# A change to a kernel

A Trainium2 kernel in raw Bass. Each change is traced through the code before it is run; then its result is given, and at the end why.

## The inputs

From the reference program:

~~~python
kernel_name = 'mk_flamingo_gated_d2_seqx_r8_3b70f5'
~~~

The reference program's inputs, by name, type and shape:

~~~text
x: float32 [32, 128, 128]
ctx_1024: float32 [32, 128, 128]
g_xattn: float32 [2]
g_ffn: float32 [2]
L0_xattn_ifgate_w: float32 [16, 384]
L0_xattn_ifgate_b: float32 [16]
L0_xattn_outnorm_w: float32 [128]
L0_ffn_W1: float32 [512, 128]
L0_ffn_b1: float32 [512]
L0_ffn_W2: float32 [128, 512]
L0_ffn_b2: float32 [128]
L1_ffn_gate_weight: float32 [8, 128]
L1_ffn_w1: float32 [8, 512, 128]
L1_ffn_b1: float32 [8, 512]
L1_ffn_w2: float32 [8, 128, 512]
L1_ffn_b2: float32 [8, 128]
~~~

## The kernel

This version passes the check below. Parts that the changes do not touch are left out, as marked.

~~~python
import math
from contextlib import ExitStack
import concourse.bass as bass
import concourse.mybir as mybir
F32 = mybir.dt.float32
BF16 = mybir.dt.bfloat16
I16 = mybir.dt.int16
I32 = mybir.dt.int32
U32 = mybir.dt.uint32
ALU = mybir.AluOpType
ACT = mybir.ActivationFunctionType
AX = mybir.AxisListType.X
P = 128
B = 32
D = 128
NH, DH = 8, 16
HID = 512
NC = HID // P
E = 8
G4 = B // 4
# ... lines 21 to 24 left out
LN_EPS, NORM_EPS, BACKEND_EPS = 1e-5, 1e-6, 5e-5
# ... lines 26 to 39 left out
LN_R = math.log(RADIX)
UP_W, DIAG_W, MEET_W = 1.079, 0.5395, 1.5
SLACK = 0.41
# ... lines 43 to 53 stand in the diff
            return stack.enter_context(nc.sbuf_tensor(name, shape, dt))
        def sem(name):
            return stack.enter_context(nc.semaphore(name))
        xs = sb("xs", [P, B, D])
        cs = sb("cs", [P, B, D])
        xn_w1 = sb("xn_w1", [P, B * D])
        kT_w2 = sb("kT_w2", [P, B * D])
        A = sb("A", [P, 16384])
# ... lines 62 to 64 left out
        PS = stack.enter_context(nc.psum_tensor("PS", [P, 8, 512], F32))
# ... lines 66 to 107 left out
        path = Bm[:, 0:4096].rearrange("p (b j) -> p b j", b=B)
        x4 = A[:, 0:4096].rearrange("p (b d) -> p b d", b=B)
        x4h = A[:, 4096:6144].bitcast(BF16)
        x4l = A[:, 6144:8192].bitcast(BF16)
        x4f = Bm[:, 8192:12288].rearrange("p (g t) -> p g t", g=G4)
# ... lines 113 to 115 left out
        w1h = xn_w1[:, 0:2048].bitcast(BF16).rearrange("p (e c t) -> p e c t", e=E, c=NC)
# ... lines 117 to 119 left out
        identf = sb("identf", [P, P])
# ... lines 121 to 123 left out
        iota2 = sb("iota2", [P, P])
# ... lines 125 to 132 left out
        pm = sb("pm", [P, 16])
        hneg = sb("hneg", [P, 8])
        hpos = sb("hpos", [P, 8])
        cst = sb("cst", [P, 8])
        bns = sb("bns", [P, B, 6])
        lnt = sb("lnt", [P, 8, B])
# ... lines 139 to 148 left out
        small_t = sb("small_t", [P, 92])
# ... lines 150 to 169 left out
        pathm = Bm[:, 4096:8192].rearrange("p (b j) -> p b j", b=B)
        hmm = sb("hmm", [P, 2, B])
        selw = A[:, 16000:16384].bitcast(BF16).rearrange("p (k n) -> p k n", k=3)
        eT = sb("eT", [P, 2, B])
        ec = sb("ec", [P, B])
# ... lines 175 to 186 left out
        cand, digit, base = seli[:, 4:7], seli[:, 8:11], seli[:, 12:15]
        ykept = Bm[:, 0:NS * 4096]
# ... lines 189 to 195 stand in the diff
            "out_cleared", "ld_ready", "sc_ready", "exp_done", "prod_done", "av_done", "ot_kept", "o_turned", "o_kept",
            "gain_ready", "norm_step", "onto_step", "osq_done", "osum_done", "root_step", "roots_ready", "weighted", "x2_ready",
            "mm_ready", "mm_turned", "mm_global", "mm_spread", "scale_ready", "x_scaled", "xq_ready",
            "xq_turned", "xqT_kept", "aw_in", "w_scaled", "wq_ready", "wq_turned", "wq_kept",
# ... lines 200 to 208 stand in the diff
        ctx_in = [sem(f"ctx_in{c}") for c in range(4)]
        raw_in = [sem(f"raw_in{c}") for c in range(4)]
        rows_in = x_in + ctx_in[:1]
        def bank(n, a=0, b=512):
            return PS[:, n, a:b]
        def bankb(n):
            return PS[:, n, 0:256].bitcast(BF16)
# ... lines 216 to 221 stand in the diff
            return (av_res if left else av)[:, :, 0:4]
        def flat(v, w):
# ... lines 224 to 230 left out
        def rep(ap, n):
            return ap.unsqueeze(1).to_broadcast([ap.shape[0], n, ap.shape[1]])
# ... lines 233 to 238 left out
        def spread_out(f):
            return f.rearrange("p (n j) -> p n j", j=4).unsqueeze(3).to_broadcast([P, 8, 4, DH])
        def last(ap, n):
            return ap.unsqueeze(2).to_broadcast([ap.shape[0], ap.shape[1], n])
# ... lines 243 to 254 left out
        def _(sp):
# ... lines 256 to 260 left out
            for c in range(4):
                sp.dma_start(xs[:, 8 * c:8 * c + 8], x[8 * c:8 * c + 8].rearrange("b t d -> t b d")).then_inc(x_in[c], 16)
                sp.dma_start(cs[:, 8 * c:8 * c + 8], ctx_[8 * c:8 * c + 8].rearrange("b t d -> t b d")).then_inc(ctx_in[c], 16)
                if c == 0:
                    for dst, src in small:
                        sp.dma_start(dst, src).then_inc(S["small_in"], 16)
            sp.wait_ge(S["consts_made"], 1)
            for copy in range(3):
                for k in range(4):
                    r = 32 * copy + 8 * k
                    sp.dma_start(b2blk[r:r + 8, k, :], m_b2).then_inc(S["b2_in"], 16)
# ... lines 272 to 288 left out
            for k, blk in enumerate([*range(NS, 3 * NS), *range(NS)]):
                sp.wait_ge(S["bias_added"], k + 1)
# ... lines 291 to 296 left out
        def _(pool):
            steps = [0]
            def link(ins):
                steps[0] += 1
                ins.then_inc(S["pool_step"], 1)
                pool.wait_ge(S["pool_step"], steps[0])
# ... lines 303 to 316 left out
            pool.affine_select(out=neg[:], in_=neg[:], compare_op=ALU.is_ge, fill=-BIG, base=0, pattern=line, channel_multiplier=-1).then_inc(S["consts_made"], 1)
            pool.wait_ge(S["consts_made"], 1)
            pool.tensor_copy(negs[0:64], neg[64:128]).then_inc(S["mask_swapped"], 1)
            pool.wait_ge(S["mask_swapped"], 1)
            pool.tensor_copy(negs[64:128], neg[0:64]).then_inc(S["mask_swapped"], 1)
            pool.wait_ge(S["mask_swapped"], 2)
            pool.wait_ge(S["consts_made"], 1)
# ... lines 324 to 357 left out
            link(pool.tensor_copy(less, identf[:]))
# ... lines 359 to 375 left out
            pool.memset(rr[:, 0:1], BIG)
            pool.memset(rt[0:HALF, 0, 0:1], 0.0).then_inc(S["rt_ready"], 1)
# ... lines 378 to 416 stand in the diff
                    for c in range(NC):
                        low(blk, e, c)
            b2f = b2blk[:].rearrange("p k d -> p (k d)")
            pool.wait_ge(S["b2_in"], 16 * 12)
            link(pool.tensor_copy(b2parts, b2f))
            pool.tensor_tensor(b2parts[64:96], b2f[64:96], b2parts[64:96], ALU.subtract).then_inc(S["b2_split"], 1)
        @block.scalar
        def _(act):
            steps = [0]
            def link(ins):
                steps[0] += 1
                ins.then_inc(S["act_step"], 1)
                act.wait_ge(S["act_step"], steps[0])
            def ln(n, halves=(0, 1)):
                for h in halves:
                    act.wait_ge(S["bn_done"], 2 * n + h + 1)
                    if n == 1 and h == 0:
                        w = slice(16 * h, 16 * h + 16)
                        link(act.activation(lnt[:, 5, w], lnt[:, 4, w], ACT.Ln, bias=cst[:, 0:1]))
                        act.activation(lnt[:, 7, w], lnt[:, 5, w], ACT.Exp, scale=-0.5).then_inc(S["ln_sqrt"], 1)
                        continue
                    act.activation(lnt[:, 5, 16 * h:16 * h + 16], lnt[:, 4, 16 * h:16 * h + 16], ACT.Sqrt, bias=cst[:, 0:1]).then_inc(S["ln_sqrt"], 1)
            act.sem_inc(S["h_gelu"], 4)
            act.preload_act_table_set("sqrt_and_others")
            def keep_ctx(g):
                act.wait_ge(S["c_turned"], g + 1)
                act.activation(kT[:, 512 * g:512 * g + 512], bank(2 + g % 2), ACT.Copy).then_inc(S["k_kept"], 1)
# ... lines 444 to 448 left out
            def keep_sums(n):
                act.wait_ge(S["gates_summed"], n + 1)
                act.activation(sums[:, n], bank(4 + n), ACT.Copy).then_inc(S["gates_kept"], 1)
# ... lines 452 to 466 left out
            act.wait_ge(S["small_in"], 16 * 9)
            act.activation(tg[:], tgr[:], ACT.Tanh).then_inc(S["tg_ready"], 1)
# ... lines 469 to 474 left out
            act.activation(nlf, nlf, ACT.Ln, bias=cst[:, 3:4]).then_inc(S["nlf_ready"], 1)
# ... lines 476 to 479 left out
            def cut(r, w, j):
# ... lines 481 to 486 left out
                act.activation(flat(side(av_cut, j), w), flat(rows_of(j, r == 1), w), ACT.Copy).then_inc(S["cut_done"], 1)
            def last_part(j):
                act.wait_ge(S["left_over"], 4 * j + 3)
                act.activation(flat(side(av_part, j), 0), flat(rows_of(j, True), 0), ACT.Identity, scale=pm[:, 4:5]).then_inc(S["part_ready"], 1)
# ... lines 491 to 498 left out
            act.activation(wtmp[:, HID:2 * HID], w2n, ACT.Identity, scale=qs[:, 3:4], bias=cst[:, 2:3]).then_inc(S["w_scaled"], 1)
# ... lines 500 to 504 left out
            def keep_turned(b):
# ... lines 506 to 508 left out
                act.activation(ot[:, b % 2].rearrange("p m t -> p (m t)"), bank(6, 0, 2 * P), ACT.Copy).then_inc(S["ot_kept"], 1)
            def keep(b):
# ... lines 511 to 514 left out
                act.activation(oall[:, b % 16, :].rearrange("p (j w) -> p j w", j=NH), own, ACT.Copy).then_inc(S["o_kept"], 1)
# ... lines 516 to 520 left out
            def roots(m):
                act.wait_ge(S["osum_done"], m + 1)
                f = lambda k: fin[:, k, 32 * m:32 * m + 32]
                if m == G4 - 1:
                    act.activation(f(0), f(1), ACT.Sqrt).then_inc(S["roots_ready"], 1)
# ... lines 526 to 529 left out
            for b in range(B):
                weights_exp(b, 0)
                weights_exp(b, 1)
                if b == 5:
                    act.wait_ge(S["power_ready"], 1)
                    act.activation(pwf[:], iota2[:], ACT.Exp, scale=0.5 * LN_R, bias=cst[:, 4:5]).then_inc(S["powers_made"], 1)
                    act.activation(pwh[:], iota2[:, 0:QC], ACT.Exp, scale=0.5 * LN_R, bias=pm[:, 10:11]).then_inc(S["powers_made"], 1)
# ... lines 537 to 563 left out
            for n in range(2):
                act.wait_ge(S["wq_turned"], n + 1)
                dst = w1q if n == 0 else w2q.rearrange("p c d -> p (c d)")
                act.activation(dst, bankb(5 + n), ACT.Copy).then_inc(S["wq_kept"], 1)
            act.activation(gwarm, cst[:, 0:1], ACT.Gelu)
            def scale_x(c):
# ... lines 570 to 572 left out
                act.activation(xqi[:, w], xn_w1[:, w], ACT.Copy, scale=qs[:, 8:9]).then_inc(S["x_scaled"], 1)
# ... lines 574 to 576 left out
            def keep_xqT(nb):
                act.wait_ge(S["xq_turned"], nb + 1)
                act.activation(xqT[:, 512 * nb:512 * nb + 512], bankb(nb % 2), ACT.Copy).then_inc(S["xqT_kept"], 1)
            def move_keys(nb):
# ... lines 581 to 584 left out
                act.activation(own[:, :, 1, ::-1], less_first[:, :, 1], ACT.Identity, bias=identf[:, 0:1]).then_inc(S["k_moved"], 1)
            keep_xqT(0)
            for nb in range(G4):
                if nb + 1 < G4:
                    keep_xqT(nb + 1)
                for c in range(NC):
                    act.wait_ge(S["ffn1_done"], NC * nb + c + 1)
                    act.activation(hid[:, c, 512 * nb:512 * nb + 512], bank(2 + c), ACT.Gelu, scale=qs[:, 12:13],
                                   bias=small_t[:, 80 + c:81 + c]).then_inc(S["gelu_done"], 1)
# ... lines 594 to 600 left out
            act.activation(aa[:], bank(6, 0, B), ACT.Copy).then_inc(S["csq_done"], 1)
            act.preload_act_table_set("sqrt_and_others")
            act.wait_ge(S["scale_ready"], 3)
            for nb in range(G4):
                part = (slice(2 if nb < 2 else 0, NC), slice(512 * nb, 512 * nb + 512))
                act.activation(hqi[:, *part], hid[:, *part], ACT.Copy, scale=qs[:, 16:17]).then_inc(S["h_scaled"], 1)
            ln(2, (0,))
            def keep_x3(g):
# ... lines 609 to 611 left out
                act.activation(xT2[:, g % 2, :], bank(g % 2), ACT.Copy, scale=-2.0).then_inc(S["x3T_kept"], 1)
            def root_distances(g):
                act.wait_ge(S["dsq_ready"], g + 1)
                own = slice(4 * g, 4 * g + 4)
                act.activation(rooted[0:HALF, own], dsq[0:HALF, own], ACT.Sqrt).then_inc(S["rooted_done"], 1)
                act.activation(rooted[HALF:P, own, ::-1], dsq[HALF:P, own], ACT.Sqrt).then_inc(S["rooted_done"], 1)
# ... lines 618 to 625 left out
            def pass_edges(e):
                s0, s1 = EACH * e, min(EACH * e + EACH, NSTEP - LAG)
                act.wait_ge(S["row_done"], s1)
                act.activation(rt[HALF:P, s0 + LAG + 1:s1 + LAG + 1, 0], rt[0:HALF, s0 + 1:s1 + 1, QC], ACT.Copy).then_inc(S["edge_kept"], 1)
            def move_codes(m):
                s0 = LAG + MOVE * m
                act.wait_ge(S["code_step"], 2 * (s0 + MOVE))
                act.activation(kb[0:HALF, MOVE * m:MOVE * m + MOVE, QC:P], kb[HALF:P, s0:s0 + MOVE, 0:QC], ACT.Copy).then_inc(S["w_moved"], 1)
# ... lines 634 to 639 left out
            act.activation(zt[:, 0:HALF], PS[0:HALF, 0, 0:HALF], ACT.Copy).then_inc(S["meet_kept"], 1)
            move_codes(MOVES - 2)
            act.wait_ge(S["meet_turned"], 2)
            act.activation(zt[:, HALF:P], PS[0:HALF, 1, 0:HALF], ACT.Copy).then_inc(S["meet_kept"], 1)
            move_codes(MOVES - 1)
            act.wait_ge(S["crossed"], 1)
            act.activation(ee[B:2 * B, HALF:HALF + 1], crossing[:, 3:4], ACT.Copy, scale=MEET_W).then_inc(S["enter_ready"], 1)
            def high(n):
                act.wait_ge(S["raw_turned"], n + 1)
                act.activation(weights(n)[0][:, n % E], four(bank(4 + n % 4)), ACT.Copy).then_inc(S["raw_kept"], 1)
            def rest(n):
                act.wait_ge(S["w_left"], n + 1)
                act.activation(weights(n)[1][:, n % E], four(bank(4 + n % 4)), ACT.Copy).then_inc(S["w_split"], 1)
            for n in range(2 * E + 1):
                if n < 2 * E:
# ... lines 655 to 675 stand in the diff
                    act.wait_ge(S["h_ready"], blk * (E * NC) + (e * NC + c + 1))
                    b1 = small_t[:, 48 + e * NC + c:49 + e * NC + c]
                    act.activation(hf[:, e % 2, c, :], bank(c), ACT.Gelu_apprx_tanh, bias=b1).then_inc(S["h_gelu"], 1)
# ... lines 679 to 700 stand in the diff
                for e in range(1, E):
                    gelu(blk, e)
                    keep_y(blk, e - 1)
                gelu(blk + 1, 0)
                keep_y(blk, E - 1)
            for e in range(1, E):
                gelu(NS, e)
                if e == 1:
                    act.wait_ge(S["gt_turned"], 1)
                    act.activation(gpT, bias_bank_b[0:96], ACT.Copy).then_inc(S["gt_kept"], 1)
                elif e <= 5:
                    for g in (2 * e - 4, 2 * e - 3):
                        act.wait_ge(S["gb_done"], g + 1)
                        act.activation(gbias[:, 512 * g:512 * g + 512], bank(6 + g % 2), ACT.Copy).then_inc(S["gb_kept"], 1)
            with act.Fori(NS + 1, G4) as blk:
                for e in range(E):
                    gelu(blk, e)
        @block.vector
        def _(dve):
            steps = [0]
            def link(ins):
                steps[0] += 1
                ins.then_inc(S["dve_step"], 1)
                dve.wait_ge(S["dve_step"], steps[0])
            def ts(out, a, s1, s2, op0, op1=ALU.bypass):
                return dve.tensor_scalar(out, a, s1, s2, op0, op1)
            def ln_stats(n, h):
# ... lines 728 to 735 left out
                dve.scalar_tensor_tensor(out=t(4), in0=t(2), scalar=1.0 / D, in1=t(6), op0=ALU.mult, op1=ALU.add).then_inc(S["bn_done"], 1)
            def ln_scales(n, h):
                w = slice(16 * h, 16 * h + 16)
                dve.wait_ge(S["ln_sqrt"], 2 * n + h + 1)
# ... lines 740 to 767 left out
            def spread(n):
                dve.wait_ge(S["mm_turned"], n + 1)
                link(dve.tensor_reduce(gq[0:2, 0:1], PS[0:2, 7, 0:P], AX, ALU.max))
                ts(gq[0:2, 2:4], identf[0:2, 0:2], gq[0:2, 0:1], None, ALU.mult).then_inc(S["mm_global"], 1)
# ... lines 772 to 783 left out
            dve.sem_inc(S["y_added"], 2)
# ... lines 785 to 788 left out
            dve.wait_ge(S["consts_made"], 1)
# ... lines 790 to 802 left out
            ts(pm[:, 10:11], pidx[:, 4:5], QC * LN_R, (0.5 - HALF) * LN_R + math.log(DIAG_W), ALU.mult, ALU.add).then_inc(S["power_ready"], 1)
# ... lines 804 to 816 left out
            for h in range(2):
# ... lines 818 to 822 left out
                if h == 0:
                    dve.wait_ge(S["small_turned"], 1)
                    link(dve.tensor_copy(small_t[:, 0:92], bank(6, 0, 92)))
                    dve.tensor_copy(gw[:, 0, 0:16], small_t[:, 0:16])
                    dve.tensor_tensor(gw[:, 1, 0:16], small_t[:, 16:32], small_t[:, 32:48], ALU.add).then_inc(S["small_kept"], 1)
                ln_scales(0, h)
                ln_apply(h, xs, xn)
            dve.wait_ge(S["small_kept"], 1)
# ... lines 831 to 851 left out
            dve.reciprocal(qs[:, 2:4], qs[:, 0:2]).then_inc(S["scale_ready"], 1)
# ... lines 853 to 939 left out
            for b in range(B):
# ... lines 941 to 951 left out
                if b == 0:
                    ts(wqb, wtmp, MAGIC, None, ALU.subtract).then_inc(S["wq_ready"], 1)
# ... lines 954 to 1008 left out
            first = xn_w1[:, 0:512]
# ... lines 1010 to 1132 left out
            meet(dve.scalar_tensor_tensor(out=m64, in0=tot, scalar=crossing[:, 0:1], in1=pwf[0:B], op0=ALU.is_le, op1=ALU.mult,
                                          accum_out=crossing[:, 1:2]), 5)
            dve.reciprocal(crossing[:, 3:4], crossing[:, 1:2]).then_inc(S["crossed"], 1)
            meet(dve.scalar_tensor_tensor(out=u64, in0=tot, scalar=crossing[:, 0:1], in1=w64, op0=ALU.is_le, op1=ALU.mult,
# ... lines 1137 to 1141 left out
            for i in reversed(range(HALF)):
                dve.scalar_tensor_tensor(out=rowm[:], in0=pwf[0:2 * B], scalar=ee[:, i + 1:i + 2], in1=kb[0:2 * B, i],
                                         op0=ALU.is_le, op1=ALU.mult, accum_out=ee[:, i:i + 1]).then_inc(S["track_done"], 1)
                dve.wait_ge(S["track_done"], HALF - i)
            dve.wait_ge(S["e_turned"], 1)
            ts(et, PS[0:HALF, 0, 0:P].bitcast(I32), LOG_A, LOG_B, ALU.mult, ALU.add).then_inc(S["track_logged"], 1)
            dve.wait_ge(S["e_turned"], 2)
            ends = bank(3, 0, 2 * B).rearrange("p (w b) -> p w b", w=2)
            link(dve.tensor_copy(eT[:, 0, :], ends[:, 0]))
            link(dve.tensor_tensor(ec[:], eT[:, 0, :], ends[:, 1], ALU.add))
            link(dve.tensor_tensor(eT[:, 1, :], eT[:, 0, :], ends[:, 1], ALU.subtract))
# ... lines 1153 to 1162 stand in the diff
                                         op0=ALU.mult, op1=ALU.add).then_inc(S["expanded_added"], 1)
            def stats(g):
                dve.wait_ge(S["expanded_added"], g + 1)
                for b in range(4 * g, 4 * g + 4):
# ... lines 1167 to 1173 stand in the diff
                link(dve.tensor_tensor(t(2), bns[:, w, 2], bns[:, w, 5], ALU.add))
                ts(t(3), t(0), -0.5, None, ALU.mult)
                link(dve.scalar_tensor_tensor(out=t(6), in0=t(1), scalar=0.25, in1=t(1), op0=ALU.mult, op1=ALU.mult))
                link(dve.scalar_tensor_tensor(out=t(4), in0=t(2), scalar=1.0 / D, in1=t(6), op0=ALU.mult, op1=ALU.add))
                link(ts(t(4), t(4), LN_EPS, None, ALU.add))
                ts(t(6), t(4), -0.5, None, ALU.mult)
                link(ts(t(7).bitcast(I32), t(4).bitcast(I32), -0.5, 1597463007.0, ALU.mult, ALU.add))
                for _ in range(3):
                    link(dve.tensor_tensor(t(5), t(7), t(7), ALU.mult))
# ... lines 1183 to 1225 stand in the diff
                dve.memset(digit[:, k:k + 1], k + 1)
            link(dve.memset(cand, 0))
            def count(k):
                return dve.tensor_scalar(selw[:, k, :], lgf, cand[:, k:k + 1].bitcast(F32), None, ALU.is_lt, ALU.add, accum_out=sel[:, k:k + 1])
            digits = lambda n: 3 if 0 < n < ROUNDS - 1 else 1
            def start_counts(n):
                for k in range(digits(n)):
                    ins = count(k)
                ins.then_inc(S["count_ready"], 1)
            def next_base(n):
                w = digits(n)
                return dve.scalar_tensor_tensor(out=base[:, 0:w], in0=digit[:, 0:w], scalar=SHIFT[n], in1=key.to_broadcast([P, w]),
                                                op0=ALU.logical_shift_left, op1=ALU.bitwise_xor)
            def round_end(n):
                w = digits(n)
                if n == 0:
                    dve.wait_ge(S["count_all"], 1)
# ... lines 1243 to 1249 left out
                dve.wait_ge(S["count_all"], n + 1)
# ... lines 1251 to 1256 left out
            def gates():
# ... lines 1258 to 1262 left out
                dve.tensor_tensor(gparts[:, :, 32:64], by_group, gparts[:, :, 0:32], ALU.subtract).then_inc(S["gl_ready"], 1)
# ... lines 1264 to 1266 left out
            def low_parts(blk, e):
                for c in range(NC):
                    dve.wait_ge(S["h_gelu"], blk * (E * NC) + (e * NC + c + 5))
                    dve.tensor_tensor(hl[:, e % 2, c, :], hf[:, e % 2, c, :], hh[:, e % 2, c, :], ALU.subtract).then_inc(S["h_low_dve"], 1)
# ... lines 1271 to 1279 left out
            def late_sum(j, e):
                for k in range(4):
                    if e:
                        dve.wait_ge(S["late_added"], j * (4 * E) + (4 * (e - 1) + k + 1))
# ... lines 1284 to 1286 left out
                    dve.scalar_tensor_tensor(out=row, in0=kept, scalar=gate, in1=row,
                                             op0=ALU.mult, op1=ALU.add).then_inc(S["late_added"], 1)
            def bias_sum(blk):
                rows = slice(512 * blk, 512 * blk + 512) if isinstance(blk, int) else bass.ds(blk * 512, 512)
                row = xs[:].rearrange("p b d -> p (b d)")[:, rows]
                dve.tensor_tensor(row, row, gbias[:, rows], ALU.add).then_inc(S["bias_added"], 1)
# ... lines 1293 to 1298 left out
            with dve.Fori(0, NS) as j:
                for half in range(2):
# ... lines 1301 to 1306 left out
                    dve.wait_ge(S["gb_kept"], G4)
                    dve.wait_ge(S["y_added"], blk * E + (E + 2))
                    bias_sum(blk)
            dve.wait_ge(S["late_added"], 4 * E * NS)
            for blk in range(NS):
                bias_sum(blk)
            for blk in range(3 * NS, G4):
                bias_sum(blk)
                dve.wait_ge(S["bias_added"], blk + 1)
# ... lines 1316 to 1322 left out
        def _(pe):
# ... lines 1324 to 1326 left out
            def spread(n):
                pe.wait_ge(S["mm_ready"], n + 1)
                pe.transpose(PS[0:2, 7, 0:P], mm[:, 0:2], identf[:]).then_inc(S["mm_turned"], 1)
                pe.wait_ge(S["mm_global"], n + 1)
                pe.matmul(bank(7, P, P + 2), ones[0:2, :], gq[0:2, 2:4], start=True, stop=True).then_inc(S["mm_spread"], 1)
            pe.sem_inc(S["y_ready"], 2)
            pe.wait_ge(S["consts_made"], 1)
            pe.wait_ge(S["small_in"], 16 * 9)
# ... lines 1335 to 1338 left out
            pe.transpose(bank(6, 84, 92), gw_n, identf[0:8, 0:8]).then_inc(S["small_turned"], 1)
# ... lines 1340 to 1354 left out
            def ctx_sums(n):
                pe.wait_ge(S["small_kept"], 1)
# ... lines 1357 to 1412 left out
            pe.wait_ge(S["mask_swapped"], 2)
# ... lines 1414 to 1538 left out
            for q in range(2):
                rows = slice(HALF * q, HALF * q + HALF)
                pe.wait_ge(S["row_done"], HALF + LAG * q)
                pe.transpose(PS[0:HALF, q, 0:HALF], rt[rows, HALF + LAG * q, 1:RTW], identf[rows, rows]).then_inc(S["meet_turned"], 1)
# ... lines 1543 to 1547 left out
            def turn_weights(n):
# ... lines 1549 to 1551 left out
                for c in range(NC):
                    ins = pe.matmul(bank(4 + n % 4, P * c, P * c + P), wraw[:, n % 4, P * c:P * c + P], identf[:],
# ... lines 1554 to 1564 left out
            pe.wait_ge(S["track_done"], HALF)
            pe.transpose(PS[0:HALF, 0, 0:HALF], ee[:, 1:HALF + 1], identf[0:2 * B, 0:2 * B])
            pe.transpose(PS[0:HALF, 0, HALF:P], ee[:, 0:HALF], identf[0:2 * B, 0:2 * B]).then_inc(S["e_turned"], 1)
            pe.wait_ge(S["track_logged"], 1)
            logs = et.rearrange("p (w c b) -> p w c b", w=2, c=2)
            pe.matmul(PS[0:HALF, 3, 0:2 * B], identf[HALF:P, HALF:P], logs[:, :, 0], start=True, stop=True)
# ... lines 1571 to 1618 stand in the diff
                    else:
                        pe.wait_ge(S["h_low_dve"], blk * (E * NC) + (e * NC + c + 1 - NS * E * NC))
                    for k in range(4):
                        o = bank(4 + e % 2, P * k, P * k + P)
                        t = slice(P * k, P * k + P)
                        pe.matmul(o, hh[:, e % 2, c, t], w2h[:, e, c, :], start=(c == 0 and k == 0), stop=False, skip_group_check=True)
                        pe.matmul(o, hh[:, e % 2, c, t], w2l[:, e, c, :], start=False, stop=False, skip_group_check=True)
                        ins = pe.matmul(o, hl[:, e % 2, c, t], w2h[:, e, c, :], start=False, stop=(c == NC - 1), skip_group_check=True)
                    if c == NC - 1:
# ... lines 1628 to 1635 stand in the diff
                    w = 1 if n in (0, ROUNDS - 1) else 3
                    pe.wait_ge(S["count_ready"], n + 1)
                    pe.matmul(bank(7, 0, w), ones[:], sel[:, 0:w], start=True, stop=True).then_inc(S["count_all"], 1)
# ... lines 1639 to 1643 left out
            def gated_bias(g):
                if g == 0:
                    pe.wait_ge(S["gt_kept"], 1)
                    pe.wait_ge(S["b2_split"], 1)
                if g >= 2:
# ... lines 1649 to 1671 stand in the diff
            outputs(0, E - 1)
            for blk in range(1, NS):
                for e in range(1, E):
                    hidden(blk, e)
                    outputs(blk, e - 1)
                hidden(blk + 1, 0)
                outputs(blk, E - 1)
            for e in range(1, E):
                hidden(NS, e)
# ... lines 1681 to 1683 left out
                outputs(NS, e - 1)
                if e == 1:
                    turn_gates()
            hidden(NS + 1, 0)
            outputs(NS, E - 1)
            pe.wait_ge(S["x4_split"], G4)
# ... lines 1690 to 1720 left out
~~~

## The check

Each version is built for the chip and then run in the instruction-level simulator with its race detector on. The run must end, and the outputs must be finite and agree with the reference within bounds. A version can fail by a data race, a semaphore race, a deadlock, NaN or inf, wrong values, a read of memory that it has not written, or a refusal by the build. The simulator fills memory that was never written with NaN and refuses most reads of bytes that still belong to an earlier tile.

## Change 1, to the kernel above

~~~diff
--- before.py
+++ after.py
@@ -43,11 +43,12 @@
 LOG_A = 2.0 / (2.0 ** 23 * math.log2(RADIX))
 LOG_B = 2.0 * (HALF - 0.5 + (0.043 - 127.0) / math.log2(RADIX))
 XCUTS = [(512, 1024), (1024, 2048), (2048, 3072), (3072, 4096)]
-SEARCH_AT = 36
+SEARCH_AT = 40
 SHIFT = [31] + [29 - 2 * n for n in range(15)] + [0]
 ROUNDS = len(SHIFT)
 COUNT_AT = {SEARCH_AT + (16 * n + 2) // 3: n for n in range(ROUNDS)}
 NS = 2
+LATE_PATHS = (2, 3, 4)
 def program(nc, x, ctx_, g_x, g_f, if_w, if_b, on_w, a_w1, a_b1, a_w2, a_b2, gate_w, m_w1, m_b1, m_w2, m_b2, out):
     with ExitStack() as stack:
         def sb(name, shape, dt=F32):
@@ -189,7 +190,7 @@
         gbias = Bm[:, NS * 4096:(NS + 1) * 4096]
         S = {n: sem(n) for n in (
             "pool_step", "dve_step", "act_step",
-            "consts_made", "mask_swapped", "small_in", "b2_in", "small_turned", "small_kept", "x4_stats", "tg_ready",
+            "consts_made", "mask_swapped", "small_in", "b2_in", "small_turned", "small_kept", "tg_ready",
             "csq_done", "aa_turned", "bn_done", "ln_sqrt", "ln_done", "shift_ready", "ln_half", "q_turned", "c_turned", "q_kept", "k_kept",
             "gates_summed", "gates_kept", "gates_turned", "gates_biased", "gates_capped", "nlf_ready", "cumsum_done", "a_ready", "a_turned",
             "m_ready", "m_turned", "m_tok_ready", "expnm_ready", "av_ready", "cut_done", "left_over", "part_ready", "mblk_ready", "vaug_ready",
@@ -200,9 +201,9 @@
             "ffn1_done", "gelu_done", "h_scaled", "hq_ready", "b2_added", "ffn2_done", "ffn2_added",
             "less_made", "k_less", "k_moved", "x3_normed", "x3T_turned", "x3T_kept", "dsum_done", "dsq_ready", "mirror_made", "rooted_done", "rows_stored", "rt_ready", "row_done", "min_done", "edge_kept",
             "power_ready", "powers_made", "code_step", "w_moved", "meet_turned", "meet_kept", "meet_done", "meet_step", "crossed", "enter_ready", "track_logged",
-            "track_done", "e_turned", "e_kept", "far_ready", "path_ready", "expanded", "expanded_added",
+            "track_done", "e_turned", "e_kept", "far_ready", "path_ready", "path_late", "expanded", "expanded_added",
             "raw_turned", "raw_kept", "w_left", "w_split",
-            "x4_scales", "x4_even", "x4_odd", "logits_kept", "x4_turned", "x4_kept", "x4_split", "logits_done", "count_ready", "count_all", "late_added", "bias_added", "gb_kept",
+            "x4_scales", "x4_even", "x4_odd", "x4_turned", "x4_kept", "x4_split", "logits_done", "count_ready", "count_all", "late_added", "bias_added", "gb_kept",
             "b2_split", "gl_ready", "gt_turned", "gt_kept", "gb_done", "h_ready", "h_gelu", "h_low_pool", "h_low_dve", "y_ready",
             "y_added", "stored")}
         x_in = [sem(f"x_in{c}") for c in range(4)]
@@ -216,6 +217,8 @@
         bias_bank_b = PS[:, 6, :].bitcast(BF16)
         def expansion_bank(g):
             return 2 + g if g in (2, 3) else 6 + g % 2
+        def turned_bank(g):
+            return 7 - g % 2 if g else 6
         def rows_of(j, left=False):
             if j:
                 return res_late if left else av_late
@@ -378,39 +381,25 @@
             for g in range(G4):
                 pool.wait_ge(S["ln_done"], 2 * G4 - 4 + g + 1)
                 pool.tensor_copy(xn[:, 4 * g:4 * g + 4, 0], lnt[:, 6, 4 * g:4 * g + 4]).then_inc(S["x3_normed"], 1)
+            def path_of(g):
+                pool.wait_ge(S["far_ready"], 4 * g + 4)
+                for b in range(4 * g, 4 * g + 4):
+                    ins = pool.tensor_scalar(path[:, b, :], pathm[:, b, :], eT[:, 1, b:b + 1], None, ALU.is_le)
+                ins.then_inc(S["path_late"], 1)
             def split_x4(g):
-                pool.wait_ge(S["x4_kept"], g + 1)
+                pool.wait_ge(S["x4_kept"], g + 2)
                 w = slice(512 * g, 512 * g + 512)
                 pool.tensor_tensor(x4l[:, w], x4f[:, g], x4h[:, w], ALU.subtract).then_inc(S["x4_split"], 1)
             def low(blk, e, c):
                 pool.wait_ge(S["h_gelu"], blk * (E * NC) + (e * NC + c + 5))
                 pool.tensor_tensor(hl[:, e % 2, c, :], hf[:, e % 2, c, :], hh[:, e % 2, c, :], ALU.subtract).then_inc(S["h_low_pool"], 1)
-            def x4_scales(p):
-                w = slice(8 * p, 8 * p + 8)
-                t = lambda k: lnt[:, k, w]
-                pool.wait_ge(S["x4_stats"], p + 1)
-                pool.tensor_tensor(t(0), bns[:, w, 1], bns[:, w, 4], ALU.add)
-                pool.tensor_tensor(t(1), bns[:, w, 1], bns[:, w, 4], ALU.subtract)
-                link(pool.tensor_tensor(t(2), bns[:, w, 2], bns[:, w, 5], ALU.add))
-                pool.tensor_scalar(t(3), t(0), -0.5, 0.0, ALU.mult, ALU.add)
-                pool.tensor_scalar(t(2), t(2), 4.0 / D, 4 * LN_EPS, ALU.mult, ALU.add)
-                link(pool.tensor_tensor(t(6), t(1), t(1), ALU.mult))
-                link(pool.tensor_tensor(t(4), t(2), t(6), ALU.add))
-                link(pool.tensor_tensor(t(7), t(4), pm[:, 13:14].to_broadcast([P, 8]), ALU.pow))
-                link(pool.tensor_tensor(t(5), t(7), t(7), ALU.mult))
-                link(pool.tensor_tensor(t(5), t(5), t(4), ALU.mult))
-                link(pool.tensor_scalar(t(5), t(5), -1.0, 3.0, ALU.mult, ALU.add))
-                link(pool.tensor_tensor(t(7), t(7), t(5), ALU.mult))
-                pool.tensor_tensor(t(1), t(3), t(7), ALU.mult).then_inc(S["x4_scales"], 1)
-            split_x4(0)
+            for g in LATE_PATHS:
+                path_of(g)
             for e in range(E):
-                if e <= 2:
-                    x4_scales(e + 1)
                 for c in range(NC):
                     low(0, e, c)
-                if e >= 3:
-                    split_x4(e - 2)
-            split_x4(G4 - 2)
+                if e >= 2:
+                    split_x4(e - 1)
             split_x4(G4 - 1)
             with pool.Fori(1, NS) as blk:
                 for e in range(E):
@@ -655,21 +644,20 @@
                     high(n)
                 if n >= 1:
                     rest(n - 1)
-            act.preload_act_table_set("gelu_apprx_tanh_and_others")
+            act.preload_act_table_set("sqrt_and_others")
             act.wait_ge(S["e_kept"], 1)
             def far(g):
                 for b in range(4 * g, 4 * g + 4):
-                    ins = act.activation(pathm[:, b, :], iota2[:], ACT.Abs, bias=ec[:, b:b + 1])
-                ins.then_inc(S["far_ready"], 1)
+                    act.activation(pathm[:, b, :], iota2[:], ACT.Abs, bias=ec[:, b:b + 1]).then_inc(S["far_ready"], 1)
             def x4_odd(g):
-                act.wait_ge(S["x4_scales"], g // 2 + 1)
+                act.wait_ge(S["x4_scales"], 1 if g < 6 else 2)
                 for b in range(4 * g, 4 * g + 4):
                     ins = act.activation(x4[:, b, :], xs[:, b, :], ACT.Identity, scale=lnt[:, 7, b:b + 1], bias=lnt[:, 1, b:b + 1])
                 ins.then_inc(S["x4_odd"], 1)
             def x4_keep(g):
                 act.wait_ge(S["x4_turned"], g + 1)
-                act.activation(x4h[:, 512 * g:512 * g + 512], bank(6 + g % 2), ACT.Copy)
-                act.activation(x4f[:, g], bank(6 + g % 2), ACT.Copy).then_inc(S["x4_kept"], 1)
+                act.activation(x4h[:, 512 * g:512 * g + 512], bank(turned_bank(g)), ACT.Copy)
+                act.activation(x4f[:, g], bank(turned_bank(g)), ACT.Copy).then_inc(S["x4_kept"], 1)
             def gelu(blk, e):
                 act.wait_ge(S["y_ready"], blk * E + (e + 1))
                 for c in range(NC):
@@ -679,22 +667,38 @@
             def keep_y(blk, e):
                 act.wait_ge(S["y_ready"], blk * E + (e + 3))
                 act.activation(ykept[:, bass.ds(blk * (512 * E) + e * 512, 512)], bank(4 + e % 2), ACT.Copy).then_inc(S["y_added"], 1)
-            for g in range(7):
+            for g in range(4):
                 far(g)
-            x4_odd(1)
-            x4_keep(0)
+            act.wait_ge(S["bn_done"], 7)
+            act.activation(lnt[:, 5, 0:4], lnt[:, 4, 0:4], ACT.Sqrt, bias=cst[:, 0:1]).then_inc(S["ln_sqrt"], 1)
+            far(4)
+            act.wait_ge(S["x4_turned"], 1)
+            act.activation(x4h[:, 0:512], bank(6), ACT.Copy).then_inc(S["x4_kept"], 1)
+            act.preload_act_table_set("gelu_apprx_tanh_and_others")
+            act.wait_ge(S["x4_split"], 1)
+            act.activation(x4f[:, 0], bank(6), ACT.Copy).then_inc(S["x4_kept"], 1)
+            gelu(0, 0)
+            for g in range(5, G4):
+                far(g)
+            gelu(0, 1)
+            keep_y(0, 0)
+            x4_odd(3)
+            gelu(0, 2)
             x4_keep(1)
-            far(7)
-            gelu(0, 0)
-            x4_odd(3)
-            for e in range(1, E):
+            x4_keep(2)
+            x4_odd(5)
+            keep_y(0, 1)
+            x4_keep(3)
+            x4_keep(4)
+            gelu(0, 3)
+            x4_odd(7)
+            x4_keep(5)
+            x4_keep(6)
+            keep_y(0, 2)
+            x4_keep(7)
+            for e in range(4, E):
                 gelu(0, e)
-                if e <= 3:
-                    x4_keep(2 * e)
-                    x4_keep(2 * e + 1)
                 keep_y(0, e - 1)
-                if e <= 2:
-                    x4_odd(2 * e + 3)
             gelu(1, 0)
             keep_y(0, E - 1)
             with act.Fori(1, NS) as blk:
@@ -1153,10 +1157,9 @@
             link(ts(eT[:, 1, :], eT[:, 1, :], 0.5, SLACK, ALU.mult, ALU.add))
             ts(ec[:], ec[:], pm[:, 11:12], pm[:, 12:13], ALU.mult, ALU.add).then_inc(S["e_kept"], 1)
             def path_of(g):
-                dve.wait_ge(S["far_ready"], g + 1)
                 for b in range(4 * g, 4 * g + 4):
-                    ins = ts(path[:, b, :], pathm[:, b, :], eT[:, 1, b:b + 1], None, ALU.is_le)
-                ins.then_inc(S["path_ready"], 1)
+                    dve.wait_ge(S["far_ready"], b + 1)
+                    ts(path[:, b, :], pathm[:, b, :], eT[:, 1, b:b + 1], None, ALU.is_le).then_inc(S["path_ready"], 1)
             def add_expanded(g):
                 dve.wait_ge(S["expanded"], g + 1)
                 dve.scalar_tensor_tensor(out=g4(xs, g), in0=four(bank(expansion_bank(g))), scalar=tg[:, 1:2], in1=g4(xs, g),
@@ -1167,7 +1170,18 @@
                     ins = dve.bn_stats(bns[:, b, :], xs[:, b, :])
                 return ins
             def first_scales():
-                w = slice(0, 8)
+                w = slice(0, 4)
+                t = lambda k: lnt[:, k, w]
+                dve.tensor_tensor(t(1), bns[:, w, 1], bns[:, w, 4], ALU.subtract)
+                dve.tensor_tensor(t(0), bns[:, w, 1], bns[:, w, 4], ALU.add)
+                link(dve.tensor_tensor(t(2), bns[:, w, 2], bns[:, w, 5], ALU.add))
+                link(dve.scalar_tensor_tensor(out=t(6), in0=t(1), scalar=0.25, in1=t(1), op0=ALU.mult, op1=ALU.mult))
+                dve.scalar_tensor_tensor(out=t(4), in0=t(2), scalar=1.0 / D, in1=t(6), op0=ALU.mult, op1=ALU.add).then_inc(S["bn_done"], 1)
+                ts(t(3), t(0), -0.5, None, ALU.mult)
+                dve.wait_ge(S["ln_sqrt"], 7)
+                link(dve.reciprocal(t(7), t(5)))
+            def x4_scales(g0, g1):
+                w = slice(4 * g0, 4 * g1 + 4)
                 t = lambda k: lnt[:, k, w]
                 dve.tensor_tensor(t(0), bns[:, w, 1], bns[:, w, 4], ALU.add)
                 dve.tensor_tensor(t(1), bns[:, w, 1], bns[:, w, 4], ALU.subtract)
@@ -1183,43 +1197,46 @@
                     link(dve.tensor_tensor(t(5), t(5), t(6), ALU.mult))
                     link(dve.scalar_tensor_tensor(out=t(7), in0=t(5), scalar=1.5, in1=t(7), op0=ALU.add, op1=ALU.mult))
                 dve.tensor_tensor(t(1), t(3), t(7), ALU.mult).then_inc(S["x4_scales"], 1)
-            def x4_even(g):
+            def x4_apply(g):
                 for b in range(4 * g, 4 * g + 4):
                     ins = dve.scalar_tensor_tensor(out=x4[:, b, :], in0=xs[:, b, :], scalar=lnt[:, 3, b:b + 1],
                                                    in1=lnt[:, 7, b:b + 1].to_broadcast([P, D]), op0=ALU.add, op1=ALU.mult)
-                ins.then_inc(S["x4_even"], 1)
+                    if g == 0:
+                        ins.then_inc(S["x4_even"], 1)
+                if g:
+                    ins.then_inc(S["x4_even"], 1)
             lgf = lg.rearrange("p b e -> p (b e)")
-            def keep_logits(g):
-                dve.wait_ge(S["logits_done"], g + 1)
-                ins = dve.tensor_copy(lgf[:, 4 * E * g:4 * E * g + 4 * E], bank(6 + g % 2, 0, 4 * E))
-                ins.then_inc(S["logits_kept"], 1)
             path_of(0)
             path_of(1)
             add_expanded(0)
-            stats(0)
+            link(stats(0))
+            first_scales()
+            x4_apply(0)
             add_expanded(1)
-            link(stats(1))
-            first_scales()
+            ins = stats(1)
+            dve.wait_ge(S["x4_kept"], 1)
+            dve.tensor_tensor(x4l[:, 0:512], bank(6), x4h[:, 0:512], ALU.subtract).then_inc(S["x4_split"], 1)
+            for g in range(2, 5):
+                add_expanded(g)
+                stats(g)
+            for g in range(5, G4):
+                path_of(g)
+            add_expanded(5)
+            link(stats(5))
+            x4_scales(1, 5)
             dve.wait_ge(S["x4_scales"], 1)
-            dve.sem_inc(S["x4_stats"], 1)
-            x4_even(0)
-            for g in range(2, 6):
-                path_of(g)
-            for p in range(1, G4 // 2):
-                add_expanded(2 * p)
-                add_expanded(2 * p + 1)
-                stats(2 * p)
-                stats(2 * p + 1).then_inc(S["x4_stats"], 1)
-                keep_logits(2 * p - 2)
-                keep_logits(2 * p - 1)
-                if p == 1:
-                    path_of(6)
-                    path_of(7)
-                dve.wait_ge(S["x4_scales"], p + 1)
-                x4_even(2 * p)
-            keep_logits(G4 - 2)
-            keep_logits(G4 - 1)
-            dve.wait_ge(S["logits_kept"], G4)
+            x4_apply(1)
+            x4_apply(2)
+            x4_apply(4)
+            add_expanded(6)
+            stats(6)
+            add_expanded(7)
+            link(stats(7))
+            x4_scales(6, 7)
+            dve.wait_ge(S["x4_scales"], 2)
+            x4_apply(6)
+            dve.wait_ge(S["logits_done"], 1)
+            link(dve.tensor_copy(lgf, bank(7, 0, B * E)))
             dve.memset(key, 0)
             dve.memset(ones32, 0xFFFFFFFF)
             for k in range(3):
@@ -1571,48 +1588,69 @@
             pe.matmul(PS[HALF:P, 3, 0:2 * B], flip, logs[:, :, 1], start=True, stop=True).then_inc(S["e_turned"], 1)
             pe.wait_ge(S["w_split"], 2 * E)
             def expand(g):
-                pe.wait_ge(S["path_ready"], g + 1)
-                if g >= 4:
-                    pe.wait_ge(S["logits_kept"], g - 3)
+                if g in LATE_PATHS:
+                    pe.wait_ge(S["path_late"], g - LATE_PATHS[0] + 1)
+                elif g:
+                    pe.wait_ge(S["path_ready"], 4 * g + 4 - (4 * len(LATE_PATHS) if g > LATE_PATHS[0] else 0))
+                if g == 4:
+                    pe.wait_ge(S["x4_kept"], 2)
+                    pe.wait_ge(S["x4_split"], 1)
+                if g >= 5:
+                    pe.wait_ge(S["expanded_added"], 2 if g == 5 else g - 1)
                 for k in range(4):
                     b = 4 * g + k
+                    if g == 0:
+                        pe.wait_ge(S["path_ready"], k + 1)
                     ins = pe.matmul(bank(expansion_bank(g), P * k, P * k + P), path[:, b, :], cs[:, b, :], start=True, stop=True)
                 ins.then_inc(S["expanded"], 1)
             def turn_x4(g):
-                pe.wait_ge(S["x4_odd" if g % 2 else "x4_even"], g // 2 + 1)
-                pe.wait_ge(S["expanded_added"], min(g + 3, G4) if g >= 2 else g + 1)
-                if g >= G4 - 2:
-                    pe.wait_ge(S["logits_kept"], g - 1)
+                if g in (3, 5, 7):
+                    pe.wait_ge(S["x4_odd"], g // 2)
+                elif g:
+                    pe.wait_ge(S["x4_even"], 4 + (1, 2, 0, 3, 0, 4)[g - 1] if g < 6 else 8)
+                if g in (1, 2):
+                    pe.wait_ge(S["expanded_added"], 9 - g)
+                elif g > 2:
+                    pe.wait_ge(S["x4_kept"], g)
+                else:
+                    pe.wait_ge(S["expanded_added"], 1)
                 for k in range(4):
-                    ins = pe.transpose(bank(6 + g % 2, P * k, P * k + P), x4[:, 4 * g + k, :], identf[:])
+                    if g == 0:
+                        pe.wait_ge(S["x4_even"], k + 1)
+                    ins = pe.transpose(bank(turned_bank(g), P * k, P * k + P), x4[:, 4 * g + k, :], identf[:])
                 ins.then_inc(S["x4_turned"], 1)
-            def logits(g):
-                pe.wait_ge(S["x4_kept"], g + 1)
-                for k in range(4):
-                    b = 4 * g + k
-                    ins = pe.matmul(bank(6 + g % 2, E * k, E * k + E), x4f[:, g, P * k:P * k + P], small_t[:, 84:92], start=True, stop=True)
+            def logits():
+                pe.wait_ge(S["x4_kept"], G4 + 1)
+                for b in range(B):
+                    g, k = b // 4, b % 4
+                    ins = pe.matmul(bank(7, E * b, E * b + E), x4f[:, g, P * k:P * k + P], small_t[:, 84:92], start=True, stop=True)
                 ins.then_inc(S["logits_done"], 1)
             expand(0)
             expand(1)
+            expand(2)
             turn_x4(0)
-            turn_x4(1)
-            expand(2)
-            expand(3)
             def hidden(blk, e):
                 xw = slice(512 * blk, 512 * blk + 512) if isinstance(blk, int) else bass.ds(blk * 512, 512)
-                if isinstance(blk, int) and e == 0:
+                first = isinstance(blk, int) and blk == e == 0
+                if first:
+                    pe.wait_ge(S["x4_kept"], 1)
+                    for c in range(NC):
+                        pe.matmul(bank(c), w1h[:, e, c, :], x4h[:, xw], start=True, stop=False)
+                    pe.wait_ge(S["x4_split"], 1)
+                elif isinstance(blk, int) and e == 0:
                     pe.wait_ge(S["x4_split"], blk + 1)
                 for c in range(NC):
                     pe.wait_ge(S["h_gelu"], blk * (E * NC) + (e * NC + c + 1))
-                    pe.matmul(bank(c), w1h[:, e, c, :], x4h[:, xw], start=True, stop=False)
+                    if not first:
+                        pe.matmul(bank(c), w1h[:, e, c, :], x4h[:, xw], start=True, stop=False)
                     pe.matmul(bank(c), w1h[:, e, c, :], x4l[:, xw], start=False, stop=False)
                     pe.matmul(bank(c), w1l[:, e, c, :], x4h[:, xw], start=False, stop=True).then_inc(S["h_ready"], 1)
                     if isinstance(blk, int):
                         counts(blk, 8 * e + c)
-                        if blk == e == 0 and c >= 2:
-                            logits(c - 2)
             def outputs(blk, e):
                 pe.wait_ge(S["y_added"], blk * E + (e + 1))
+                if isinstance(blk, int) and blk == 0 and e < 2:
+                    pe.wait_ge(S["expanded_added"], e + 3)
                 for c in range(NC):
                     if isinstance(blk, int) and blk < NS:
                         pe.wait_ge(S["h_low_pool"], blk * (E * NC) + (e * NC + c + 1))
@@ -1628,8 +1666,6 @@
                         ins.then_inc(S["y_ready"], 1)
                     if isinstance(blk, int):
                         counts(blk, 8 * e + 8 + 4 + c)
-                        if blk == 0 and e <= 2 and c in (1, 2):
-                            logits(2 * e + 1 + c)
             def counts(blk, place):
                 n = COUNT_AT.get(8 * E * blk + place)
                 if n is not None:
@@ -1649,23 +1685,28 @@
                     pe.wait_ge(S["gb_kept"], g - 1)
                 pe.matmul(bank(6 + g % 2), gpT[:, P * g:P * g + P], b2parts, start=True, stop=True).then_inc(S["gb_done"], 1)
             hidden(0, 0)
+            expand(3)
             expand(4)
+            hidden(0, 1)
             expand(5)
-            hidden(0, 1)
-            turn_x4(2)
-            turn_x4(3)
             outputs(0, 0)
             expand(6)
             expand(7)
             hidden(0, 2)
+            turn_x4(1)
+            turn_x4(2)
+            outputs(0, 1)
+            turn_x4(3)
             turn_x4(4)
+            hidden(0, 3)
             turn_x4(5)
-            outputs(0, 1)
-            hidden(0, 3)
             turn_x4(6)
+            outputs(0, 2)
             turn_x4(7)
-            outputs(0, 2)
-            for e in range(4, E):
+            hidden(0, 4)
+            logits()
+            outputs(0, 3)
+            for e in range(5, E):
                 hidden(0, e)
                 outputs(0, e - 1)
             hidden(1, 0)
~~~

### Trace

1. Hunks in order.
 - Constants: `SEARCH_AT` 36 to 40; `LATE_PATHS = (2, 3, 4)`.
 - Semaphores: `x4_stats` and `logits_kept` go, `path_late` comes. `turned_bank(g)` is 6 for g=0, else 7 - g%2.
 - Pool: gains `path_of` for g 2..4, loses `x4_scales`; `split_x4` waits `x4_kept` g+2 and covers g 1..7.
 - ACT: sqrt set first, `far_ready` per b, `x4_scales` thresholds, a new order with a Sqrt on lnt columns 0:4.
 - DVE: `path_ready` per b, `first_scales` over 4 columns, `x4_scales(1,5)` and `(6,7)`, the first `x4l` split, one logits copy.
 - PE: new waits in `expand` and `turn_x4`, a single `logits()` in bank 7, split `hidden(0,0)`, new order.

2. Path counts. DVE posts `path_ready` 8 for g 0,1, then 12 more for g 5..7. `expand` waits k+1 for g=0 and 8 for g=1; g=5 waits 24-12=12, g=6 16, g=7 20. Each equals the last increment of its group. Pool posts `path_late` 1, 2, 3 after `far_ready` 12, 16, 20; `expand` waits g-1. Exact.

3. Who makes eT for Pool? DVE writes `eT[:, 1, :]` through `link`, then `ec` posts `e_kept`; ACT waits `e_kept` before `far`, and Pool waits `far_ready`. The operands are SBUF with a [P,1] scalar, so GpSimd's bar on PSUM is not touched. The default of `op1` in `pool.tensor_scalar(..., None, ALU.is_le)` is not printed; the Trainium skill does not say.

4. First normalisation. `ln` for n=0..2 makes six `bn_done` and six `ln_sqrt` (part of the `ln(2)` calls is left out), so 7 belongs to `first_scales`. `t(4)` posts 7, ACT takes Sqrt of `lnt[:, 4, 0:4]` with the sqrt set loaded, and DVE waits `ln_sqrt` 7. `t(3)` is not linked, yet the later `link(dve.reciprocal(...))` waits on a later instruction of the strict FIFO, so it is complete before `x4_apply(0)`. The ACT order is far(0..3), Sqrt, far(4), so expand(0) and path 0,1 do not depend on anything behind the Sqrt wait.

5. Bank 6 at the start. expand(0) writes it, DVE adds (`expanded_added` 1), turn_x4(0) waits 1 and `x4_even` k+1. ACT copies to `x4h` and posts `x4_kept` 1; DVE then reads bank 6 and posts `x4_split` 1; ACT waits `x4_split` 1 and reads bank 6 for `x4f`, posting `x4_kept` 2. ACT and DVE never read the bank together, which the PSUM page of the Trainium skill counts as a collision. expand(4) returns to bank 6 only after `x4_kept` 2 and `x4_split` 1.

6. Could Pool and DVE both meet a wait on `x4_split`? Pool's first increment needs `x4_kept` 3, which ACT reaches only after its own wait for `x4_split` 1. So value 1 is DVE's, 2 is Pool's g=1, and the total is 1+7=8, matching `pe.wait_ge(S["x4_split"], G4)`. Closed.

7. Other banks. expand 2 and 3 use banks 4 and 5; `outputs(0,0)` waits `expanded_added` 3 and `outputs(0,1)` waits 4. expand(5) in bank 7 waits 2, expand(6) in bank 6 waits 5, expand(7) in bank 7 waits 6: each is the add of the bank's last user. turn_x4(1) waits 8; turn_x4(2) waits only 7 although bank 7 needs add 7, that is 8. The suspicion closes because turn_x4(1) stands before it on PE and has already waited for 8.

8. Turn counts. `x4_even` is 4 after g=0, then 5, 6, 7, 8 for g 1, 2, 4, 6; the expression gives 5, 6, 7, 8. `x4_odd` is 1, 2, 3 for 3, 5, 7, matching g//2. `x4_keep(g)` brings `x4_kept` to g+2, so turn(g) waiting g means keep(g-2), the last reader of its bank. Last trip: turn(7) in bank 6 waits 7, keep(5). `logits` waits 9, after keep(6) and keep(7); 256 fp32 columns fit a 2 KiB bank, and no group accumulates across matmuls.

9. Deadlock walk. PE: expand 0, 1, 2, turn 0, hidden 0, expand 3, 4, hidden 1. hidden(0,1) needs gelu(0,0), which ACT reaches after `x4_split` 1. DVE adds 2, 3, 4 while ACT runs far 5..7; DVE path 5..7 frees expand(5). outputs(0,0) needs Pool's low(0,0), which follows path_of(4) with `far_ready` 20 already posted. add(5) frees expand(7); scales and adds 6, 7 follow without ACT.

10. Continue. ACT: gelu 1, keep_y 0 (`y_ready` 3), x4_odd(3), gelu 2, after which PE turns 1 and 2, then outputs(0,1). ACT keeps 1, 2, runs x4_odd(5), keep_y 1 (`y_ready` 4). PE turn 3 needs `x4_odd` 1 and `x4_kept` 3; turn 4 needs 4. hidden(0,3) needs gelu 2. ACT keep 3, keep 4, gelu 3, x4_odd(7). PE turn 5 needs `x4_kept` 5, turn 6 needs 6; outputs(0,2) needs `y_added` 3, given by keep_y 0. keep 5, 6, keep_y 2, keep 7 follow. Pool's split(1) stands behind low(0,2), which outputs(0,2) needs, not the reverse. No cycle.

11. Does `ykept` overwrite `path`? Both start at Bm 0; keep_y(0,e) writes the 512 columns of path group e. It waits for outputs(0,e), and expand(e) precedes that on PE; group 0..2 expands precede outputs(0,0). Block 1 covers `pathm`, whose readers all come before the expands of their groups. `gbias` shares `x4f`; its printed use comes in block 2, after logits.

12. Scales and tables. `x4_scales(1,5)` comes after `link(stats(5))`, and ACT's x4_odd(3) and (5) wait 1, x4_odd(7) waits 2. Columns 4:24 and 24:32 are disjoint from ACT's 0:4. Abs, Copy and Identity run across the set change; Gelu follows the gelu preload.

13. Search places. n=0 falls at 40, hidden(0,5) c=0, after logits; n=16 at 126, block 1 place 62, outputs(1,6) c=2. Places 8e+0..3 and 8e+4..7 are all visited there. DVE copies bank 7 before `count_ready`, so the count matmul cannot overwrite unread logits.

14. No fault was found on the printed lines. The riskiest access is the triple sharing of bank 6 by ACT, DVE and expand(4), closed by `pe.wait_ge(S["x4_kept"], 2)` with `act.wait_ge(S["x4_split"], 1)`. What remains open is the Pool comparison's default second op and left-out lines. The forecast is a pass.

Verdict before the run: it passes the check (chance of passing: 83 in 100).

### Result

The version passed the check. It also gave the right result on a Trainium2 chip.

## Why change 1 passed

A near version failed with a data race:

~~~text
PsumBankConflict: PSUM bank conflict (core 0): DVE READ(PS) and the earlier Activation READ(PS) both use PSUM bank 6, partitions 0-31, and nothing orders them: the earlier instruction is Activation instruction #437 and engine DVE is only synchronized with Activation instructions through #436.
Prior Instruction I-1436 : ACT Activation out=[dt.float32@Bm_set+8192:[[14848, 128], [1, 512]]] in=[dt.float32@PS_set+3072:[[4096, 128], [1, 512]], 0, 1, 0] func=ActivationFunctionType.Copy  update:S[x4_kept]++1
[cut]
~~~

From that version to this one:

~~~diff
--- before.py
+++ after.py
@@ -676,4 +676,5 @@
             act.activation(x4h[:, 0:512], bank(6), ACT.Copy).then_inc(S["x4_kept"], 1)
             act.preload_act_table_set("gelu_apprx_tanh_and_others")
+            act.wait_ge(S["x4_split"], 1)
             act.activation(x4f[:, 0], bank(6), ACT.Copy).then_inc(S["x4_kept"], 1)
             gelu(0, 0)
~~~

The easiest place to break is PSUM bank 6 after `turn_x4(0)`. Two engines read it: ACT copies it to `x4h[:, 0:512]` and later to `x4f[:, 0]`, and DVE subtracts `x4h` from `bank(6)` to make `x4l[:, 0:512]`.

DVE starts after `dve.wait_ge(S["x4_kept"], 1)`, so ACT's first read is behind it. ACT's second read is held by `act.wait_ge(S["x4_split"], 1)`, which DVE's subtraction posts on completion. The three reads therefore follow one another. `expand(4)`, which writes bank 6 next, waits for `x4_kept` 2 and `x4_split` 1.

The near version lacks only that ACT wait. Its message names a DVE read and the earlier Activation read of bank 6, partitions 0-31, and prints the Activation as a Copy into `Bm_set+8192`, the start of `x4f`. DVE was synchronized with ACT only through #436, while the copy is #437.

The deciding rule comes from the PSUM page and the message alike: two engines may not use one bank and quadrant at once, two reads included. On the chip the page reports `PSUM_COLLISION` and mostly wrong data for colliding readers. This version was right on the chip; a chip run of the near version is not shown.

In the kernel before the change, Pool split `x4f` from SBUF, and DVE did not read the turned bank for it.

The trace in hindsight. The forecast was right, and step 5 decided it: it ordered the three reads of bank 6 by `x4_kept` 1 and `x4_split` 1, which is the place where the near version failed. Step 6 supports it, since value 1 of `x4_split` can come only from DVE. The recounts hold: `path_ready` 8, 12, 16, 20; `x4_kept` up to 9; `x4_split` 1+7=8; search places 40 and 126. The pass settles the doubt of step 3 about the unprinted default of `op1` in Pool's comparison, as far as building and this run go. Step 4 rested partly on left-out lines for the six earlier `ln_sqrt` increments.

To carry over. When a change lets a second engine read a PSUM bank directly, check that a wait separates it from every read of that bank and quadrant by the other engine, the later ones included, because two reads also conflict.
